# A change to a kernel

A Trainium2 kernel in raw Bass. Each change is traced through the code before it is run; then its result is given, and at the end why.

## The inputs

From the reference program:

~~~python
kernel_name = 'mk_sandwich_d2_jaxref_r8_f75e14'
~~~

The reference program's inputs, by name, type and shape:

~~~text
L0_attn_x: float32 [1, 2048, 256]
L0_attn_Wq: float32 [256, 2048]
L0_attn_Wk: float32 [256, 2048]
L0_attn_Wv: float32 [256, 2048]
L0_attn_Wo: float32 [2048, 256]
L0_attn_betas: float32 [1, 16, 1, 128]
L0_ffn_w_gate: float32 [1024, 256]
L0_ffn_w_up: float32 [1024, 256]
L0_ffn_w_down: float32 [256, 1024]
L1_attn_w_qkv: float32 [768, 256]
L1_attn_b_qkv: float32 [768]
L1_attn_w_out: float32 [256, 256]
L1_attn_b_out: float32 [256]
L1_ffn_gate_w: int32 [1024, 256]
L1_ffn_gate_scale: float32 [1024]
L1_ffn_up_w: int32 [1024, 256]
L1_ffn_up_scale: float32 [1024]
L1_ffn_down_w: int32 [256, 1024]
L1_ffn_down_scale: float32 [256]
~~~

## The kernel

This version passes the check below. Parts that the changes do not touch are left out, as marked.

~~~python
from contextlib import ExitStack
import concourse.bass as bass
from concourse import mybir
F32 = mybir.dt.float32
F32R = mybir.dt.float32r
BF16 = mybir.dt.bfloat16
I32 = mybir.dt.int32
ALU = mybir.AluOpType
ACT = mybir.ActivationFunctionType
AX_X = mybir.AxisListType.X
P = 128
D = 256
KD = D // P
T = 2048
TILES = T // P
CHUNK = 512
R = CHUNK // P
CHUNKS = T // CHUNK
# ... lines 19 to 21 left out
def reach(eng, sem, value):
    if isinstance(value, int) and value <= 0:
        return
    eng.wait_ge(sem, value)
def stand_alone(eng, passed):
    eng.sem_inc(passed, 1)
# ... lines 28 to 31 left out
def cols(n, width):
    return bass.ds(n * width, width)
class Mem:
# ... lines 35 to 42 left out
    def sb(self, name, shape, dt=F32):
        return self.ctx.enter_context(self.nc.sbuf_tensor(f"{self.phase}_{name}", shape, dt))
    def ps(self, name, shape, dt=F32):
        return self.ctx.enter_context(self.nc.psum_tensor(f"{self.phase}_{name}", shape, dt))
    def sem(self, name):
        self.sems.append(self.nc.alloc_semaphore(f"{self.phase}_{name}"))
        return self.sems[-1]
# ... lines 50 to 88 left out
    def __init__(self, m, core, name="turn"):
        self.core = core
        self.xn = m.sb(name + "_xn", [P, R, D])
        self.turned = m.ps(name + "_turned", [P, KD, CHUNK])
# ... lines 93 to 120 left out
        self.ident = m.sb("ident", [P, P])
    def hold_x(self, nc, ctx):
        self.x = Mem(nc, ctx, "core").sb("x", [P, TILES, D])
# ... lines 124 to 127 left out
def phase_input(nc, core, x_in):
    with ExitStack() as ctx:
# ... lines 130 to 141 left out
        def _(pool):
            pool.memset(core.ident[:], 0.0).then_inc(zeroed, 1)
            pool.wait_ge(zeroed, 1)
            pool.affine_select(out=core.ident[:], in_=core.ident[:], compare_op=ALU.not_equal, fill=1.0, base=0,
                               pattern=[[-1, P]], channel_multiplier=1).then_inc(ident_ready, 1)
# ... lines 147 to 170 left out
        self.core, self.bank_of = core, bank_of
# ... lines 172 to 190 left out
def phase_ffn(nc, core, name, w_gate, w_up, w_down, scales=None, out=None):
    ZERO_POINT = 128.0
    with ExitStack() as ctx:
# ... lines 194 to 221 left out
        stored = m.sem("stored")
# ... lines 223 to 230 left out
        for w, (src, hi, lo) in enumerate(((gate_src, gate_hi, gate_lo), (up_src, up_hi, up_lo))):
# ... lines 232 to 258 left out
        def _(pe):
# ... lines 260 to 273 left out
            def down(n, j):
# ... lines 275 to 277 left out
                for r in range(R):
                    at = slice(r * P, (r + 1) * P)
# ... lines 280 to 377 left out
HEADS = 16
DH = 128
SEG = 64
G = 4
# ... lines 382 to 390 left out
class Beat:
    def __init__(self, m, name, per=1):
        self.sem, self.per = m.sem(name), per
    def credit(self, eng):
        eng.sem_inc(self.sem, CREDIT)
    def at(self, n, m=None):
        return n * self.per + (CREDIT + (self.per if m is None else m))
    def wait(self, eng, n, m=None):
        eng.wait_ge(self.sem, self.at(n, m))
    def wait_alone(self, eng, passed, n, m=None):
        self.wait(eng, n, m)
        stand_alone(eng, passed)
    def wait_before(self, eng, n, back=1):
        eng.wait_ge(self.sem, n * self.per + (CREDIT + 1 - back))
def phase_memory_attention(nc, core, y_out, sigmoids, w_q, w_k, w_v, w_o, betas):
    with ExitStack() as ctx:
        m = Mem(nc, ctx, "mem")
        W = G * DH
# ... lines 409 to 426 left out
        probs = m.sb("probs", [P, G, P])
        row_max, neg_max = m.sb("row_max", [P, G]), m.sb("neg_max", [P, G])
        row_sum, inv_sum = m.sb("row_sum", [P, G]), m.sb("inv_sum", [P, G])
# ... lines 430 to 433 left out
        from_memory, weighted_memory, att = (m.sb(n, [P, W]) for n in ("from_memory", "weighted_memory", "att"))
# ... lines 435 to 438 left out
        out_ps = m.ps("out_ps", [P, W])
# ... lines 440 to 448 left out
        pool_passed, dve_passed = m.sem("pool_passed"), m.sem("dve_passed")
# ... lines 450 to 453 left out
        relued, exped = Beat(m, "relued", 4), Beat(m, "exped", 4)
# ... lines 455 to 458 left out
        max_ready, neg_ready = Beat(m, "max_ready"), Beat(m, "neg_ready")
# ... lines 460 to 469 left out
        KINDS = ("k", "q", "v", "k", "q", "v")
        EVEN, ODD = 0, 1
        Q_ROWS = {EVEN: slice(0, SEG), ODD: slice(SEG, P)}
        K_ROWS = {EVEN: slice(SEG, P), ODD: slice(0, SEG)}
# ... lines 474 to 476 left out
        class Pair:
            def __init__(self, g, i, b, p, kind):
# ... lines 479 to 481 left out
                ends = kind in ("switch", "last")
# ... lines 483 to 549 left out
        def _(pool):
            for s in (keyed, v_rest_ready, memory_weighted):
                s.credit(pool)
            def key_order(h, c, b, part):
                src, dst = ((core.xt_hi, keyed_hi[b]), (core.xt_lo, keyed_lo[b]))[part]
# ... lines 555 to 569 left out
            pool.affine_select(out=mask[:, 0:SEG], in_=mask[:, 0:SEG], compare_op=ALU.is_ge, fill=NEG, base=-SEG,
                               pattern=[[-1, SEG]], channel_multiplier=1).then_inc(mask_steps, 1)
            pool.affine_select(out=mask[:, SEG:P], in_=mask[:, SEG:P], compare_op=ALU.is_ge, fill=NEG, base=0,
                               pattern=[[-1, SEG]], channel_multiplier=1).then_inc(mask_steps, 1)
            pool.wait_ge(mask_steps, 3)
            pool.affine_select(out=mask[:, SEG:P], in_=mask[:, SEG:P], compare_op=ALU.is_ge, fill=NEG, base=SEG - 1,
                               pattern=[[0, SEG]], channel_multiplier=-1).then_inc(mask_steps, 1)
# ... lines 577 to 595 left out
        def _(pe):
            for s in (projected, scored, retrieved, updated, sigma_turned, probs_turned, att_turned, attended, y_ready):
                s.credit(pe)
            def unit(h, c, b, u):
# ... lines 600 to 608 left out
                kind, half = KINDS[u], u // 3
                w_h, w_l = hi["kqv".index(kind)], lo["kqv".index(kind)]
                if kind == "v":
                    at = slice(half * P, (half + 1) * P)
# ... lines 613 to 654 left out
            def update(n, seg):
# ... lines 656 to 658 left out
                rows = K_ROWS[seg]
# ... lines 660 to 729 left out
        def _(act):
# ... lines 731 to 737 left out
            def unit(h, b, u):
                projected.wait(act, h, u + 1)
                bank = proj_ps[:, u % 2, :]
                kind, half = KINDS[u], u // 3
# ... lines 742 to 745 left out
                dst = (k_t if kind == "k" else q_t)[b]
# ... lines 747 to 752 left out
            def retrieval(n, seg):
# ... lines 754 to 756 left out
                rows = Q_ROWS[seg]
                for h in range(G):
                    at = (h % 2) * (DH + 1)
# ... lines 760 to 777 left out
            for i in range(2):
                act.activation(o_hi[:, i * (HEADS // 2):(i + 1) * (HEADS // 2), :], raw_o[i], ACT.Copy).then_inc(o_hi_ready, 1)
            for u in range(UNITS):
                unit(0, 0, u)
            def pair(x):
# ... lines 783 to 789 left out
                act.activation(sigma_k[:], turn_ps[:], ACT.Copy).then_inc(sigma_k_ready.sem, 1)
# ... lines 791 to 806 left out
                act.activation(probs_t[:], turn_ps[:], ACT.Copy).then_inc(probs_t_ready.sem, 1)
# ... lines 808 to 814 left out
        def _(dve):
# ... lines 816 to 818 left out
            def split_weights(g, i):
                w_hi.wait(dve, g, i + 1)
                dve.tensor_tensor(lo[i][:], raw[i][:], hi[i][:].bitcast(F32), ALU.subtract).then_inc(w_lo.sem, 1)
            def unit(h, b, u):
                kind, half = KINDS[u], u // 3
# ... lines 824 to 826 left out
                exped.wait(dve, h, s + 1)
                heads = slice(2 * half, 2 * half + 2)
# ... lines 829 to 831 left out
                for seg in (EVEN, ODD):
                    to = 3 * seg if kind == "k" else 2 - seg
# ... lines 834 to 836 left out
                if kind == "k":
# ... lines 838 to 841 left out
                    dve.reduce_sum(z_step[b][:, heads, :, :].rearrange("p h t s -> p (h t) s"), keys,
                                   AX_X).then_inc(z_ready.sem, 1)
            def retrieval(x, seg):
                retrieved.wait(dve, x.n, seg + 1)
                dve.reciprocal(inv_den[:], read_ps[:, :, DH:2 * (DH + 1):DH + 1]).then_inc(den_ready.sem, 1)
                den_ready.wait(dve, x.n, seg + 1)
                rows = K_ROWS[seg]
                for h in range(G):
                    at = (h % 2) * (DH + 1)
# ... lines 851 to 857 left out
            def update(x, seg):
# ... lines 859 to 861 left out
                else:
                    dve.tensor_tensor(memory[:, :, 0:DH], memory[:, :, 0:DH], update_ps[:], ALU.subtract)
                    z = memory[:, :, DH]
                    dve.tensor_tensor(z, z, z_step[x.b][:, :, x.p, 1 - seg], ALU.add).then_inc(memory_ready.sem, 1)
            def score_max(n):
                scored.wait_alone(dve, dve_passed, n)
# ... lines 868 to 870 left out
                t.then_inc(max_ready.sem, 1)
                max_ready.wait(dve, n)
                dve.tensor_scalar(neg_max[:], row_max[:], -1.0, None, ALU.mult).then_inc(neg_ready.sem, 1)
# ... lines 874 to 882 left out
            def att_part(n, slot):
                att_hi_ready.wait(dve, n)
                columns = slice(slot * ROWS, (slot + 1) * ROWS)
                dve.tensor_tensor(att_lo[:, :, columns], turned_rows(), att_hi[:, :, columns].bitcast(F32),
                                  ALU.subtract).then_inc(att_lo_ready.sem, 1)
# ... lines 888 to 891 left out
            dve.tensor_scalar(beta_heads[:, 0, :], beta_heads[:, 0, :], 1.0, None, ALU.add).then_inc(beta_steps, 1)
            dve.wait_ge(beta_steps, 2)
            dve.reciprocal(beta_heads[:, 0, :], beta_heads[:, 0, :]).then_inc(beta_steps, 1)
            dve.wait_ge(beta_steps, 3)
            dve.tensor_scalar(beta_heads[:, 1, :], beta_heads[:, 0, :], -1.0, 1.0, ALU.mult, ALU.add).then_inc(beta_steps, 1)
            for i in range(2):
                dve.wait_ge(o_hi_ready, i + 1)
                part = slice(i * (HEADS // 2), (i + 1) * (HEADS // 2))
                dve.tensor_tensor(o_lo[:, part, :], raw_o[i], o_hi[:, part, :].bitcast(F32), ALU.subtract).then_inc(o_lo_ready, 1)
# ... lines 901 to 905 left out
            def pair(x):
# ... lines 907 to 925 left out
                dve.reciprocal(inv_sum[:], row_sum[:]).then_inc(inv_sum_ready.sem, 1)
# ... lines 927 to 932 left out
def phase_residual(nc, core, x_in, y_in, name):
    with ExitStack() as ctx:
# ... lines 935 to 941 left out
        def _(sp):
            for c in range(CHUNKS):
                for src, dst in ((y_in, y), (x_in[0], core.x)):
                    sp.dma_start(dst[:, c * R:(c + 1) * R, :],
                                 src[c * CHUNK:(c + 1) * CHUNK, :].rearrange("(a p) d -> p a d", p=P)).then_inc(loaded[c], 16)
        @block.vector
        def _(dve):
            def chunk(c):
# ... lines 950 to 955 left out
                dve.tensor_tensor(core.x_chunk(c), core.x_chunk(c), y_normed[:].rearrange("p a d -> p (a d)"),
                                  ALU.add).then_inc(x_updated, 1)
# ... lines 958 to 975 left out
H1 = 16
HD = 16
QB = (T // P)
TERMS = ((0, 0), (0, 1), (1, 0), (0, 2), (2, 0), (1, 1))
MAX_ROW = HD * len(TERMS)
STACK = MAX_ROW + 3
PARTS = 3
def phase_qkv(nc, core, values, w_qkv, b_qkv, q_parts, k_parts):
    NB = 3 * D // P
    QK = 4
    with ExitStack() as ctx:
        m = Mem(nc, ctx, "qkv")
        raw = m.sb("raw", [P, NB, D])
        w_hi, w_lo = m.sb("w_hi", [P, KD, NB * P], F32R), m.sb("w_lo", [P, KD, NB * P], F32R)
        bias = m.sb("bias", [P, NB])
        biased = m.sb("biased", [P, NB, CHUNK])
        rest = m.sb("rest", [P, QK, CHUNK])
        parts = m.sb("parts", [P, QK, PARTS, CHUNK], BF16)
        qkv_ps = m.ps("qkv_ps", [P, NB, CHUNK])
        v_ps = m.ps("v_ps", [P, 2, CHUNK])
        raw_loaded, bias_loaded = m.sem("raw_loaded"), m.sem("bias_loaded")
        projected, biased_ready = m.sem("projected"), m.sem("biased_ready")
# ... lines 998 to 1003 stand in the diff
        block = m.start()
        @block.sync
        def _(sp):
            sp.dma_start(raw[:], w_qkv.rearrange("(j p) n -> p j n", p=P)).then_inc(raw_loaded, 16)
            with nc.allow_non_contiguous_dma(reason="one bias per partition"):
                sp.dma_start(bias[:], b_qkv.rearrange("(j p) -> p j", p=P)).then_inc(bias_loaded, 16)
# ... lines 1010 to 1020 stand in the diff
            pe.wait_ge(turning.lo_ready, len(units))
            def turn_values(n, j):
                pe.wait_ge(biased_ready, NB * n + j + 1)
                reach(pe, v_copied, 2 * n + (j - QK) - 1)
                for r in range(R):
                    last = pe.transpose(v_ps[:, j - QK, r * P:(r + 1) * P], biased[:, j, r * P:(r + 1) * P], core.ident[:])
                last.then_inc(v_turned, 1)
            def chunk(n):
                for j in range(NB):
                    reach(pe, biased_ready, NB * n + j + 1 - NB)
                    for k in range(KD):
                        for i, (w, x) in enumerate(((w_hi, core.xt_hi), (w_hi, core.xt_lo), (w_lo, core.xt_hi))):
                            last = pe.matmul(qkv_ps[:, j, :], w[:, k, j * P:(j + 1) * P], x[:, k, cols(n, CHUNK)],
# ... lines 1034 to 1039 left out
        def _(dve):
            turning.dve(dve, units)
            dve.wait_ge(bias_loaded, 16)
            def chunk(n):
                for s in range(NB + 2):
                    if s < NB:
                        dve.wait_ge(projected, NB * n + s + 1)
                        if s < QK:
                            reach(dve, rest_ready, QK * n + s + 1 - QK)
                        else:
                            reach(dve, v_turned, 2 * n + (s - QK) + 1 - 2)
                        dve.tensor_scalar(biased[:, s, :], qkv_ps[:, s, :], bias[:, s:s + 1],
                                          HD ** -0.5 if s < 2 else 1.0, ALU.add, ALU.mult).then_inc(biased_ready, 1)
                    if 0 <= s - 1 < QK:
                        j = s - 1
                        dve.wait_ge(part0_ready, QK * n + j + 1)
                        dve.tensor_tensor(rest[:, j, :], biased[:, j, :], parts[:, j, 0, :], ALU.subtract).then_inc(rest_ready, 1)
                    if 0 <= s - 2 < QK:
                        j = s - 2
                        dve.wait_ge(part1_ready, QK * n + j + 1)
                        dve.tensor_tensor(parts[:, j, 2, :], rest[:, j, :], parts[:, j, 1, :], ALU.subtract).then_inc(part2_ready, 1)
            first_then_loop(dve, CHUNKS, chunk)
        @block.scalar
        def _(act):
            turning.act(act, units)
            def chunk(n):
# ... lines 1066 to 1072 stand in the diff
                        act.wait_ge(rest_ready, QK * n + j + 1)
                        act.activation(parts[:, j, 1, :], rest[:, j, :], ACT.Copy).then_inc(part1_ready, 1)
                for j in range(2):
                    act.wait_ge(v_turned, 2 * n + j + 1)
# ... lines 1077 to 1355 stand in the diff
        raw = m.sb("raw", [P, KD, D])
        w_hi, w_lo = m.sb("w_hi", [P, KD, D], F32R), m.sb("w_lo", [P, KD, D], F32R)
        bias = m.sb("bias", [P, D])
        att_hi, att_lo = m.sb("att_hi", [P, KD, CHUNK], F32R), m.sb("att_lo", [P, KD, CHUNK], F32R)
        y, y_normed = m.sb("y", [P, R, D]), m.sb("y_normed", [P, R, D])
        post, pre, turn = Stats(m, "post"), Stats(m, "pre"), Turn(m, core)
        att_ps, y_ps = m.ps("att_ps", [P, KD, CHUNK]), m.ps("y_ps", [P, R // 2, 2 * D])
        w_loaded, b_loaded = m.sem("w_loaded"), m.sem("b_loaded")
        att_chunk = m.sb("att_chunk", [P, R, D])
        att_staged, pool_passed = m.sem("att_staged"), m.sem("pool_passed")
# ... lines 1366 to 1371 left out
        def _(sp):
            sp.dma_start(raw[:], w_out.rearrange("(j p) n -> p j n", p=P)).then_inc(w_loaded, 16)
            sp.dma_start(bias[:], b_out.rearrange("(a n) -> a n", a=1).to_broadcast([P, D])).then_inc(b_loaded, 16)
        @block.tensor
        def _(pe):
            turning.pe(pe, units, lambda w: pe.wait_ge(w_loaded, 16))
            pe.wait_ge(turning.lo_ready, len(units))
            def chunk(c):
                reach(pe, att_lo_ready, KD * c)
                for k in range(KD):
                    for r in range(R):
                        last = pe.transpose(att_ps[:, k, r * P:(r + 1) * P], att_chunk[:, r, k * P:(k + 1) * P], core.ident[:])
# ... lines 1384 to 1386 left out
                for r in range(R):
                    at = slice(r * P, (r + 1) * P)
# ... lines 1389 to 1399 left out
        def _(pool):
            def chunk(c):
                reach(pool, att_turned, KD * c)
                stand_alone(pool, pool_passed)
                pool.tensor_copy(att_chunk[:], att[:, cols(c, R), :]).then_inc(att_staged, 1)
            first_then_loop(pool, CHUNKS, chunk)
        @block.scalar
        def _(act):
            turning.act(act, units)
            def chunk(c):
                reach(act, projected, c)
                for k in range(KD):
                    act.wait_ge(att_turned, KD * c + k + 1)
                    act.activation(att_hi[:, k, :], att_ps[:, k, :], ACT.Copy).then_inc(att_hi_ready, 1)
# ... lines 1414 to 1418 left out
        def _(dve):
            turning.dve(dve, units)
            dve.wait_ge(b_loaded, 16)
            def chunk(c):
                for k in range(KD):
                    dve.wait_ge(att_hi_ready, KD * c + k + 1)
                    dve.tensor_tensor(att_lo[:, k, :], att_ps[:, k, :], att_hi[:, k, :].bitcast(F32),
                                      ALU.subtract).then_inc(att_lo_ready, 1)
                dve.wait_ge(projected, c + 1)
                for r in range(R):
                    last = dve.tensor_tensor(y[:, r, :], y_ps[:, r // 2, (r % 2) * D:(r % 2 + 1) * D], bias[:], ALU.add)
# ... lines 1430 to 1435 left out
                dve.tensor_tensor(core.x_chunk(c), core.x_chunk(c), y_normed[:].rearrange("p a d -> p (a d)"),
                                  ALU.add).then_inc(x_updated, 1)
                dve.wait_ge(x_updated, c + 1)
                pre.dve_variance(dve, core.x_tile(c), c)
                pre.dve_rstd(dve, c)
                pre.dve_normalise(dve, lambda r: turn.xn[:, r, :], core.x_tile(c)).then_inc(turn.xn_ready, 1)
                turn.dve_lo(dve, c, c)
# ... lines 1443 to 1451 stand in the diff
        core = Core(nc, ctx)
        phase_input(nc, core, x)
        phase_memory_attention(nc, core, memory_att, sigmoids, w_q, w_k, w_v, w_o, betas)
        core.hold_x(nc, ctx)
        phase_residual(nc, core, x, memory_att, "res0")
        phase_ffn(nc, core, "ffn0", w_gate0, w_up0, w_down0)
# ... lines 1458 to 1464 stand in the diff
        "L0_ffn_w_gate", "L0_ffn_w_up", "L0_ffn_w_down",
        "L1_attn_w_qkv", "L1_attn_b_qkv", "L1_attn_w_out", "L1_attn_b_out",
        "L1_ffn_gate_w", "L1_ffn_gate_scale", "L1_ffn_up_w", "L1_ffn_up_scale", "L1_ffn_down_w", "L1_ffn_down_scale"]
def kernel(**inputs):
# ... lines 1469 to 1474 left out
    for name in _INS:
        a = np.ascontiguousarray(inputs[name])
        arrays[name] = a
        args.append(nc.dram_tensor(name, a.shape, mybir.dt.from_np(a.dtype), kind="ExternalInput").ap())
    out = nc.dram_tensor("out", (1, T, D), F32, kind="ExternalOutput").ap()
# ... lines 1480 to 1482 left out
~~~

## The check

Each version is built for the chip and then run in the instruction-level simulator with its race detector on. The run must end, and the outputs must be finite and agree with the reference within bounds. A version can fail by a data race, a semaphore race, a deadlock, NaN or inf, wrong values, a read of memory that it has not written, or a refusal by the build. The simulator fills memory that was never written with NaN and refuses most reads of bytes that still belong to an earlier tile.

## Change 1, to the kernel above

~~~diff
--- before.py
+++ after.py
@@ -998,6 +998,7 @@
         part0_ready, rest_ready, part1_ready, part2_ready = (m.sem(s) for s in ("part0_ready", "rest_ready", "part1_ready", "part2_ready"))
         stored = [m.sem(f"stored{j}") for j in range(QK)]
         v_turned, v_copied = m.sem("v_turned"), m.sem("v_copied")
+        STORES = (16 * PARTS, 16 * PARTS, 16, 16)
         turning = TurnWeights(m, core, lambda u: v_ps[:, u % 2, :])
         units = [([raw[:, j, k * P:(k + 1) * P] for j in range(j0, j0 + 3)], w_hi[:, k, j0 * P:(j0 + 3) * P],
                   w_lo[:, k, j0 * P:(j0 + 3) * P], 0) for k in range(KD) for j0 in (0, 3)]
@@ -1010,11 +1011,16 @@
             with sp.Fori(0, CHUNKS) as n:
                 for j in range(QK):
                     sp.wait_ge(part2_ready, QK * n + j + 1)
-                    dst = (q_parts, q_parts, k_parts, k_parts)[j]
-                    rows = slice((j % 2) * P, (j % 2 + 1) * P)
-                    sp.dma_start(dst[:, rows, cols(n, CHUNK)].rearrange("a p n -> p a n"), parts[:, j, :, :]).then_inc(stored[j], 16)
+                    if j < 2:
+                        heads = slice(j * (H1 // 2), (j + 1) * (H1 // 2))
+                        for part in range(PARTS):
+                            sp.dma_start(q_parts[part, :, bass.ds(n, 1), heads, :].rearrange("d c h n -> (c h) d n"),
+                                         parts[:, j, part, :]).then_inc(stored[j], 16)
+                    else:
+                        rows = slice((j % 2) * P, (j % 2 + 1) * P)
+                        sp.dma_start(k_parts[:, rows, cols(n, CHUNK)].rearrange("a p n -> p a n"), parts[:, j, :, :]).then_inc(stored[j], 16)
             for j in range(QK):
-                sp.wait_ge(stored[j], 16 * CHUNKS)
+                sp.wait_ge(stored[j], STORES[j] * CHUNKS)
         @block.tensor
         def _(pe):
             turning.pe(pe, units, lambda w: pe.wait_ge(raw_loaded, 16))
@@ -1066,7 +1072,7 @@
                 for s in range(QK + 1):
                     if s < QK:
                         act.wait_ge(biased_ready, NB * n + s + 1)
-                        reach(act, stored[s], 16 * n)
+                        reach(act, stored[s], STORES[s] * n)
                         act.activation(parts[:, s, 0, :], biased[:, s, :], ACT.Copy).then_inc(part0_ready, 1)
                     if s > 0:
                         j = s - 1
@@ -1077,279 +1083,240 @@
                     act.activation(values[:, cols(n, R), j * P:(j + 1) * P], v_ps[:, j, :].rearrange("p (a d) -> p a d", a=R),
                                    ACT.Copy).then_inc(v_copied, 1)
             first_then_loop(act, CHUNKS, chunk)
-def phase_attention(nc, core, att, values, q_parts, k_parts, max_parts):
+def phase_attention(nc, core, att, values, q_parts, k_parts):
     GROUPS1 = H1 // G
     with ExitStack() as ctx:
         m = Mem(nc, ctx, "att")
-        q_stack = m.sb("q_stack", [P, 2, G, T], BF16)
+        q_stack = m.sb("q_stack", [P, 2, CHUNKS, G, CHUNK], BF16)
         k_stack = m.sb("k_stack", [P, 2, G, T], BF16)
-        v_ones = m.sb("v_ones", [P, QB, G, 2 * HD])
+        v_ones = m.sb("v_ones", [P, 2, QB, G, 2 * HD])
         probs = m.sb("probs", [P, 2, 2, 2, CHUNK])
         causal = m.sb("causal", [P, P])
         masked = m.sb("masked", [P, 2, P])
-        maxima = m.sb("maxima", [P, G, QB, 5])
-        neg_max, row_max = m.sb("neg_max", [P, G * QB]), m.sb("row_max", [P, G * QB])
-        max_rest = m.sb("max_rest", [G * QB, 2, P])
-        max_split = m.sb("max_split", [G * QB, PARTS, P], BF16)
+        maxima = m.sb("maxima", [P, CHUNKS, G * R, 5])
+        neg_max, row_max = m.sb("neg_max", [P, G * R]), m.sb("row_max", [P, G * R])
+        max_rest = m.sb("max_rest", [G * R, 2, P])
+        max_split = m.sb("max_split", [G * R, PARTS, P], BF16)
         out_t = m.sb("out_t", [P, CHUNK])
         inv_sum = m.sb("inv_sum", [P, R, G])
         keyed_ps = m.ps("keyed_ps", [P, 2, 2, CHUNK])
         rows_ps = m.ps("rows_ps", [P, 2, CHUNK])
         out_ps = m.ps("out_ps", [P, CHUNK])
         misc_ps = m.ps("misc_ps", [P, CHUNK])
-        E_STEPS = [(c, kb) for c in range(CHUNKS) for kb in range(R * (c + 1))]
-        M_STEPS = [(c, r, kc) for c in range(CHUNKS) for r in range(R) for kc in range(c + 1)]
-        NS = len(E_STEPS)
-        N_DIAGONAL = CHUNKS * R
-        assert len(M_STEPS) == NS
-        stacks_loaded = Beat(m, "stacks_loaded", 16 * 2 * len(TERMS))
-        max_loaded = Beat(m, "max_loaded", 16)
-        max_stored = Beat(m, "max_stored", 16)
-        v_ones_ready = Beat(m, "v_ones_ready")
-        rows_scored, rows_reduced = Beat(m, "rows_scored", NS * G), Beat(m, "rows_reduced", NS * G)
-        max_ready, neg_max_ready, max_turned = Beat(m, "max_ready"), Beat(m, "neg_max_ready"), Beat(m, "max_turned")
-        split_steps, max_split_ready = Beat(m, "split_steps", 4), Beat(m, "max_split_ready")
-        keyed_scored, exped = Beat(m, "keyed_scored", NS * 2), Beat(m, "exped", NS * 2)
-        triangled = Beat(m, "triangled", N_DIAGONAL * 2)
-        weighted = Beat(m, "weighted", NS)
-        out_copied, out_turned, inv_ready, out_ready = (Beat(m, s, CHUNKS) for s in ("out_copied", "out_turned", "inv_ready", "out_ready"))
+        E_STEPS = [(g, c, kb) for g in range(GROUPS1) for c in range(CHUNKS) for kb in range(R * (c + 1))]
+        M_STEPS = [(g, c, r, kc) for g in range(GROUPS1) for c in range(CHUNKS) for r in range(R) for kc in range(c + 1)]
+        STEPS = len(E_STEPS)
+        assert len(M_STEPS) == STEPS
+        OF_GROUP = STEPS // GROUPS1
+        LEAD = OF_GROUP // 2
+        TURNS = STEPS + LEAD + 4
+        ends = [s for s in range(STEPS) if s + 1 == STEPS or E_STEPS[s][:2] != E_STEPS[s + 1][:2]]
+        diagonals = [s for s, (g, c, kb) in enumerate(E_STEPS) if kb >= R * c]
+        misc_uses = [[(what, ends.index(s)) for what, s in (("max", t - 1), ("out", t - 2 - LEAD)) if s in ends]
+                     for t in range(TURNS)]
+        uses_before = [sum(len(u) for u in misc_uses[:t]) for t in range(TURNS)]
+        stacks_loaded = [m.sem(f"stacks_loaded{i}") for i in range(2)]
+        STACKS = 16 * 2 * len(TERMS)
+        max_loaded = m.sem("max_loaded")
+        v_ones_ready = m.sem("v_ones_ready")
+        rows_scored, rows_reduced = m.sem("rows_scored"), m.sem("rows_reduced")
+        max_ready, neg_max_ready, max_turned = m.sem("max_ready"), m.sem("neg_max_ready"), m.sem("max_turned")
+        split_steps, max_split_ready = m.sem("split_steps"), m.sem("max_split_ready")
+        keyed_scored, exped = m.sem("keyed_scored"), m.sem("exped")
+        triangled = m.sem("triangled")
+        weighted = m.sem("weighted")
+        out_copied, out_turned, inv_ready, out_ready = (m.sem(s) for s in ("out_copied", "out_turned", "inv_ready", "out_ready"))
+        misc_read = m.sem("misc_read")
         prepared, ones_rows = m.sem("prepared"), m.sem("ones_rows")
-        pool_passed, dve_passed, pe_passed = m.sem("pool_passed"), m.sem("dve_passed"), m.sem("pe_passed")
-        slot = lambda g: g % 2
         block = m.start()
-        def passes(eng, prologue, group):
-            prologue(0)
-            with eng.Fori(0, GROUPS1 - 1) as g:
-                group(g, False)
-            group(GROUPS1 - 1, True)
+        def off_of(s):
+            g, c, kb = E_STEPS[s]
+            return max(0, kb - R * c) * P
         @block.sync
         def _(sp):
-            stacks_loaded.credit(sp), max_loaded.credit(sp), max_stored.credit(sp)
             def load_stacks(g):
-                if not (isinstance(g, int) and g == 0):
-                    weighted.wait_before(sp, g - 1)
-                for stack, src, which in ((q_stack, q_parts, 0), (k_stack, k_parts, 1)):
-                    for t, term in enumerate(TERMS):
-                        rows = src[term[which], cols(g, G * HD), :].rearrange("(h d) n -> d h n", d=HD)
-                        sp.dma_start(stack[t * HD:(t + 1) * HD, bass.ds(slot(g), 1), :, :].rearrange("d a h n -> d (a h) n"),
-                                     rows).then_inc(stacks_loaded.sem, 16)
-            def move_max(g):
-                max_split_ready.wait(sp, g)
-                sp.dma_start(max_parts.rearrange("a r n -> r a n"), max_split[:]).then_inc(max_stored.sem, 16)
-                max_stored.wait(sp, g)
-                sp.dma_start(q_stack[MAX_ROW:STACK, bass.ds(slot(g), 1), :, :].rearrange("d a h n -> d (a h n)"),
-                             max_parts.rearrange("a r n -> a (r n)")).then_inc(max_loaded.sem, 16)
-            def prologue(g):
-                load_stacks(0)
-                move_max(0)
-            def group(g, last):
-                if not last:
+                for t, (q_part, k_part) in enumerate(TERMS):
+                    at = slice(t * HD, (t + 1) * HD)
+                    sp.dma_start(q_stack[at, g % 2, :, :, :].rearrange("d c h n -> d c (h n)"),
+                                 q_parts[q_part, :, :, g * G:(g + 1) * G, :].rearrange("d c h n -> d c (h n)")
+                                 ).then_inc(stacks_loaded[g % 2], 16)
+                    sp.dma_start(k_stack[at, g % 2, :, :],
+                                 k_parts[k_part, g * G * HD:(g + 1) * G * HD, :].rearrange("(h d) n -> d h n", d=HD)
+                                 ).then_inc(stacks_loaded[g % 2], 16)
+            load_stacks(0)
+            load_stacks(1)
+            for k, end in enumerate(ends):
+                g, c, kb = E_STEPS[end]
+                sp.wait_ge(max_split_ready, k + 1)
+                for part in range(PARTS):
+                    sp.dma_start(q_stack[MAX_ROW + part:MAX_ROW + part + 1, g % 2, c, :, :].rearrange("a h n -> a (h n)"),
+                                 max_split[:, part, :]).then_inc(max_loaded, 16)
+                if c == CHUNKS - 1 and g >= 1 and g + 1 < GROUPS1:
+                    sp.wait_ge(weighted, OF_GROUP * g)
                     load_stacks(g + 1)
-                    move_max(g + 1)
-            passes(sp, prologue, group)
+            sp.wait_ge(max_loaded, 16 * PARTS * len(ends))
         @block.gpsimd
         def _(pool):
-            v_ones_ready.credit(pool), triangled.credit(pool)
             pool.memset(k_stack[MAX_ROW:P, :, :, :], 1.0).then_inc(ones_rows, 1)
             pool.wait_ge(ones_rows, 1)
             pool.memset(causal[:], 0.0).then_inc(prepared, 1)
-            pool.memset(v_ones[:], 0.0).then_inc(prepared, 1)
             pool.memset(maxima[:], NEG).then_inc(prepared, 1)
-            pool.wait_ge(prepared, 3)
+            pool.wait_ge(prepared, 2)
             pool.affine_select(out=causal[:], in_=causal[:], compare_op=ALU.is_ge, fill=NEG, base=0,
                                pattern=[[-1, P]], channel_multiplier=1).then_inc(prepared, 1)
-            pool.memset(v_ones[:, :, :, HD:HD + 1], 1.0).then_inc(prepared, 1)
+            pool.memset(v_ones[:], 0.0).then_inc(prepared, 1)
+            pool.wait_ge(prepared, 4)
+            pool.memset(v_ones[:, :, :, :, HD:HD + 1], 1.0).then_inc(prepared, 1)
             pool.wait_ge(prepared, 5)
-            def group(g):
-                weighted.wait_before(pool, g)
-                stand_alone(pool, pool_passed)
-                pool.tensor_copy(v_ones[:, :, :, 0:HD], values[:, :, cols(g, G * HD)].rearrange("p b (h d) -> p b h d", d=HD)
-                                 ).then_inc(v_ones_ready.sem, 1)
-                d = 0
-                for s, (c, kb) in enumerate(E_STEPS):
-                    r = kb - R * c
-                    if r < 0:
-                        continue
-                    for hp in range(2):
-                        exped.wait_alone(pool, pool_passed, g, 2 * s + hp + 1)
-                        block_ = probs[:, s % 2, hp, :, r * P:(r + 1) * P]
-                        pool.affine_select(out=block_, in_=block_, compare_op=ALU.is_ge, fill=0.0, base=0,
-                                           pattern=[[0, 2], [1, P]], channel_multiplier=-1).then_inc(triangled.sem, 1)
-            with pool.Fori(0, GROUPS1) as g:
-                group(g)
+            def gather_values(g):
+                reach(pool, weighted, OF_GROUP * (g - 1))
+                pool.tensor_copy(v_ones[:, g % 2, :, :, 0:HD],
+                                 values[:, :, g * G * HD:(g + 1) * G * HD].rearrange("p b (h d) -> p b h d", d=HD)
+                                 ).then_inc(v_ones_ready, 1)
+            gather_values(0)
+            gather_values(1)
+            for s in diagonals:
+                g, c, kb = E_STEPS[s]
+                if g >= 1 and g + 1 < GROUPS1 and (c, kb) == (1, R):
+                    gather_values(g + 1)
+                for hp in range(2):
+                    pool.wait_ge(exped, 2 * s + hp + 1)
+                    block_ = probs[:, s % 2, hp, :, off_of(s):off_of(s) + P]
+                    pool.affine_select(out=block_, in_=block_, compare_op=ALU.is_ge, fill=0.0, base=0,
+                                       pattern=[[0, 2], [1, P]], channel_multiplier=-1).then_inc(triangled, 1)
         @block.tensor
         def _(pe):
-            for s in (rows_scored, max_turned, keyed_scored, weighted, out_turned):
-                s.credit(pe)
             pe.wait_ge(ones_rows, 1)
-            def stack_at(stack, rows, g, h, at, size):
-                return stack[0:rows, bass.ds(slot(g), 1), h, at:at + size].rearrange("k a n -> k (a n)")
-            def row_scores(g, s):
-                c, r, kc = M_STEPS[s]
+            def row_scores(s, heads):
+                if s >= STEPS:
+                    return
+                g, c, r, kc = M_STEPS[s]
+                if s % OF_GROUP == 0 and heads.start == 0:
+                    pe.wait_ge(stacks_loaded[g % 2], STACKS * (g // 2 + 1))
                 width = CHUNK if kc < c else (r + 1) * P
+                for h in heads:
+                    reach(pe, rows_reduced, G * s + h - 1)
+                    pe.matmul(rows_ps[:, h % 2, 0:width], q_stack[0:MAX_ROW, g % 2, c, h, r * P:(r + 1) * P],
+                              k_stack[0:MAX_ROW, g % 2, h, kc * CHUNK:kc * CHUNK + width], start=True, stop=True).then_inc(rows_scored, 1)
+            def key_scores(s, hp):
+                if not 0 <= s < STEPS:
+                    return
+                g, c, kb = E_STEPS[s]
+                if kb == 0 and hp == 0:
+                    pe.wait_ge(max_loaded, 16 * PARTS * (CHUNKS * g + c + 1))
+                reach(pe, exped, 2 * (s - 1) + hp + 1)
+                for a in range(2):
+                    h = 2 * hp + a
+                    last = pe.matmul(keyed_ps[:, hp, a, off_of(s):CHUNK], k_stack[0:STACK, g % 2, h, kb * P:(kb + 1) * P],
+                                     q_stack[0:STACK, g % 2, c, h, off_of(s):CHUNK], start=True, stop=True)
+                last.then_inc(keyed_scored, 1)
+            def weigh(s):
+                if not 0 <= s < STEPS:
+                    return
+                g, c, kb = E_STEPS[s]
+                pe.wait_ge(exped, 2 * s + 2)
+                if s in diagonals:
+                    pe.wait_ge(triangled, 2 * diagonals.index(s) + 2)
+                if kb == 0:
+                    reach(pe, out_copied, CHUNKS * g + c)
+                    pe.wait_ge(v_ones_ready, g + 1)
                 for h in range(G):
-                    rows_reduced.wait_before(pe, g, 0 - (G * s + h) + 2)
-                    pe.matmul(rows_ps[:, h % 2, 0:width], stack_at(q_stack, MAX_ROW, g, h, (R * c + r) * P, P),
-                              stack_at(k_stack, MAX_ROW, g, h, kc * CHUNK, width), start=True, stop=True).then_inc(rows_scored.sem, 1)
-            def turn_max(g):
-                neg_max_ready.wait(pe, g)
-                out_turned_free(g)
-                stand_alone(pe, pe_passed)
-                pe.transpose(misc_ps[0:G * QB, 0:P], neg_max[:], core.ident[:]).then_inc(max_turned.sem, 1)
-            def out_turned_free(g):
-                out_ready.wait_before(pe, g)
-            def key_scores(g, s):
-                c, kb = E_STEPS[s]
-                off = max(0, kb - R * c) * P
-                for hp in range(2):
-                    exped.wait_before(pe, g, 2 - (2 * s + hp))
-                    for a in range(2):
-                        last = pe.matmul(keyed_ps[:, hp, a, off:CHUNK], stack_at(k_stack, STACK, g, 2 * hp + a, kb * P, P),
-                                         stack_at(q_stack, STACK, g, 2 * hp + a, c * CHUNK + off, CHUNK - off),
-                                         start=True, stop=True)
-                    last.then_inc(keyed_scored.sem, 1)
-            def weigh(g, s, d):
-                c, kb = E_STEPS[s]
-                off = max(0, kb - R * c) * P
-                exped.wait(pe, g, 2 * s + 2)
-                if kb >= R * c:
-                    triangled.wait(pe, g, 2 * (R * c + kb - R * c) + 2)
-                if kb == 0:
-                    out_copied.wait_before(pe, g, 1 - c)
-                for h in range(G):
-                    last = pe.matmul(out_ps[2 * HD * h:2 * HD * (h + 1), off:CHUNK], v_ones[:, kb, h, :],
-                                     probs[:, s % 2, h // 2, h % 2, off:CHUNK], start=(kb == 0), stop=(kb == R * (c + 1) - 1),
+                    last = pe.matmul(out_ps[2 * HD * h:2 * HD * (h + 1), off_of(s):CHUNK], v_ones[:, g % 2, kb, h, :],
+                                     probs[:, s % 2, h // 2, h % 2, off_of(s):CHUNK], start=(kb == 0), stop=(kb == R * (c + 1) - 1),
                                      tile_position=(0, 2 * HD * h))
-                last.then_inc(weighted.sem, 1)
-            def turn_out(g, c):
-                out_copied.wait(pe, g, c + 1)
-                out_ready.wait_before(pe, g, 1 - c)
-                if c == 0:
-                    split_steps.wait(pe, g)
+                last.then_inc(weighted, 1)
+            def turn_max(k):
+                pe.wait_ge(neg_max_ready, k + 1)
+                pe.transpose(misc_ps[0:G * R, 0:P], neg_max[:], core.ident[:]).then_inc(max_turned, 1)
+            def turn_out(k):
+                pe.wait_ge(out_copied, k + 1)
                 for r in range(R):
                     last = pe.transpose(misc_ps[:, r * P:(r + 1) * P], out_t[:, r * P:(r + 1) * P], core.ident[:])
-                last.then_inc(out_turned.sem, 1)
-            def prologue(g):
-                stacks_loaded.wait(pe, 0)
-                for s in range(NS):
-                    row_scores(0, s)
-                turn_max(0)
-            def group(g, last):
-                v_ones_ready.wait(pe, g)
-                max_loaded.wait(pe, g)
-                if not last:
-                    stacks_loaded.wait(pe, g + 1)
-                pending = None
-                for s, (c, kb) in enumerate(E_STEPS):
-                    key_scores(g, s)
-                    if not last:
-                        row_scores(g + 1, s)
-                    if s > 0:
-                        weigh(g, s - 1, None)
-                    if pending is not None and kb == 1:
-                        turn_out(g, pending)
-                        pending = None
-                    if kb == R * (c + 1) - 1:
-                        pending = c
-                weigh(g, NS - 1, None)
-                turn_out(g, CHUNKS - 1)
-                if not last:
-                    turn_max(g + 1)
-            passes(pe, prologue, group)
+                last.then_inc(out_turned, 1)
+            for t in range(TURNS):
+                e = t - LEAD
+                key_scores(e, 0)
+                row_scores(t, range(0, 1))
+                key_scores(e, 1)
+                row_scores(t, range(1, 3))
+                weigh(e - 1)
+                row_scores(t, range(3, 4))
+                for i, (what, k) in enumerate(misc_uses[t]):
+                    reach(pe, misc_read, uses_before[t] + i)
+                    turn_max(k) if what == "max" else turn_out(k)
         @block.scalar
         def _(act):
-            exped.credit(act), out_copied.credit(act)
-            def copy_out(g, c):
-                weighted.wait(act, g, sum(R * (x + 1) for x in range(c + 1)))
-                out_turned.wait_before(act, g, 1 - c)
-                act.activation(out_t[:], out_ps[:], ACT.Copy).then_inc(out_copied.sem, 1)
-            def group(g):
-                pending = None
-                for s, (c, kb) in enumerate(E_STEPS):
-                    off = max(0, kb - R * c) * P
+            for s in range(STEPS + 2):
+                if s < STEPS:
+                    off = off_of(s)
                     for hp in range(2):
-                        keyed_scored.wait(act, g, 2 * s + hp + 1)
+                        act.wait_ge(keyed_scored, 2 * s + hp + 1)
                         if hp == 0:
-                            weighted.wait_before(act, g, 2 - s)
+                            reach(act, weighted, s - 1)
                         act.activation(probs[:, s % 2, hp, :, off:CHUNK], keyed_ps[:, hp, :, off:CHUNK],
-                                       ACT.Exp).then_inc(exped.sem, 1)
-                    if pending is not None:
-                        copy_out(g, pending)
-                        pending = None
-                    if kb == R * (c + 1) - 1:
-                        pending = c
-                copy_out(g, CHUNKS - 1)
-            with act.Fori(0, GROUPS1) as g:
-                group(g)
+                                       ACT.Exp).then_inc(exped, 1)
+                if s - 1 in ends:
+                    k = ends.index(s - 1)
+                    act.wait_ge(weighted, s)
+                    reach(act, out_turned, k)
+                    act.activation(out_t[:], out_ps[:], ACT.Copy).then_inc(out_copied, 1)
         @block.vector
         def _(dve):
-            for s in (rows_reduced, max_ready, neg_max_ready, split_steps, max_split_ready, inv_ready, out_ready):
-                s.credit(dve)
-            dve.wait_ge(prepared, 5)
-            def reduce_rows(g, s):
-                c, r, kc = M_STEPS[s]
+            dve.wait_ge(prepared, 3)
+            def reduce_rows(s):
+                g, c, r, kc = M_STEPS[s]
                 for h in range(G):
-                    rows_scored.wait(dve, g, G * s + h + 1)
-                    if kc == c and r == 0:
-                        stand_alone(dve, dve_passed)
-                    ps, to = rows_ps[:, h % 2, :], maxima[:, h, R * c + r, :]
+                    dve.wait_ge(rows_scored, G * s + h + 1)
+                    ps, to = rows_ps[:, h % 2, :], maxima[:, c, h * R + r, :]
                     if kc < c:
-                        last = dve.reduce_max(to[:, kc:kc + 1], ps, AX_X)
+                        last = dve.reduce_max(to[:, kc + 1:kc + 2], ps, AX_X)
                     else:
                         if r > 0:
-                            dve.reduce_max(to[:, kc:kc + 1], ps[:, 0:r * P], AX_X)
+                            dve.reduce_max(to[:, kc + 1:kc + 2], ps[:, 0:r * P], AX_X)
                         last = dve.tensor_tensor_reduce(masked[:, h % 2, :], ps[:, r * P:(r + 1) * P], causal[:], 1.0, NEG,
-                                                        ALU.add, ALU.max, to[:, 4:5])
-                    last.then_inc(rows_reduced.sem, 1)
-            def finish_max(g):
-                rows_reduced.wait(dve, g)
-                dve.reduce_max(row_max[:], maxima[:].rearrange("p h b s -> p (h b) s"), AX_X).then_inc(max_ready.sem, 1)
-                max_ready.wait(dve, g)
-                dve.tensor_scalar(neg_max[:], row_max[:], -1.0, None, ALU.mult).then_inc(neg_max_ready.sem, 1)
-            def split_max(g):
-                max_turned.wait(dve, g)
-                max_stored.wait_before(dve, g, 16 - 15)
-                turned = misc_ps[0:G * QB, 0:P]
-                dve.tensor_copy(max_split[:, 0, :], turned).then_inc(split_steps.sem, 1)
-                split_steps.wait(dve, g, 1)
-                dve.tensor_tensor(max_rest[:, 0, :], turned, max_split[:, 0, :], ALU.subtract).then_inc(split_steps.sem, 1)
-                split_steps.wait(dve, g, 2)
-                dve.tensor_copy(max_split[:, 1, :], max_rest[:, 0, :]).then_inc(split_steps.sem, 1)
-                split_steps.wait(dve, g, 3)
-                dve.tensor_tensor(max_rest[:, 1, :], max_rest[:, 0, :], max_split[:, 1, :], ALU.subtract).then_inc(split_steps.sem, 1)
-                split_steps.wait(dve, g, 4)
-                dve.tensor_copy(max_split[:, 2, :], max_rest[:, 1, :]).then_inc(max_split_ready.sem, 1)
-            def divide(g, c):
-                out_turned.wait(dve, g, c + 1)
+                                                        ALU.add, ALU.max, to[:, 0:1])
+                    last.then_inc(rows_reduced, 1)
+            def finish_max(s):
+                k, c = ends.index(s), M_STEPS[s][1]
+                dve.wait_ge(rows_reduced, G * (s + 1))
+                dve.reduce_max(row_max[:], maxima[:, c, :, 0:c + 2], AX_X).then_inc(max_ready, 1)
+                dve.wait_ge(max_ready, k + 1)
+                dve.tensor_scalar(neg_max[:], row_max[:], -1.0, None, ALU.mult).then_inc(neg_max_ready, 1)
+            def split_max(k):
+                STEPS_OF = 4
+                dve.wait_ge(max_turned, k + 1)
+                reach(dve, max_loaded, 16 * PARTS * k)
+                turned = misc_ps[0:G * R, 0:P]
+                dve.tensor_copy(max_split[:, 0, :], turned).then_inc(split_steps, 1)
+                dve.wait_ge(split_steps, STEPS_OF * k + 1)
+                dve.tensor_tensor(max_rest[:, 0, :], turned, max_split[:, 0, :], ALU.subtract).then_inc(split_steps, 1)
+                dve.wait_ge(split_steps, STEPS_OF * k + 2)
+                dve.tensor_copy(max_split[:, 1, :], max_rest[:, 0, :]).then_inc(split_steps, 1)
+                dve.wait_ge(split_steps, STEPS_OF * k + 3)
+                dve.tensor_tensor(max_rest[:, 1, :], max_rest[:, 0, :], max_split[:, 1, :], ALU.subtract).then_inc(split_steps, 1)
+                dve.wait_ge(split_steps, STEPS_OF * k + 4)
+                dve.tensor_copy(max_split[:, 2, :], max_rest[:, 1, :]).then_inc(max_split_ready, 1)
+                dve.wait_ge(max_split_ready, k + 1)
+            def divide(k):
+                g, c, kb = E_STEPS[ends[k]]
+                dve.wait_ge(out_turned, k + 1)
                 turned = misc_ps[:].rearrange("p (r h d) -> p r h d", r=R, h=G)
-                dve.reciprocal(inv_sum[:], turned[:, :, :, HD]).then_inc(inv_ready.sem, 1)
-                inv_ready.wait(dve, g, c + 1)
+                dve.reciprocal(inv_sum[:], turned[:, :, :, HD]).then_inc(inv_ready, 1)
+                dve.wait_ge(inv_ready, k + 1)
                 for r in range(R):
-                    out = att[:, R * c + r, cols(g, G * HD)].rearrange("p (h d) -> p h d", h=G)
+                    out = att[:, R * c + r, g * G * HD:(g + 1) * G * HD].rearrange("p (h d) -> p h d", h=G)
                     last = dve.tensor_tensor(out, turned[:, r, :, 0:HD],
                                              inv_sum[:, r, :].unsqueeze(2).to_broadcast([P, G, HD]), ALU.mult)
-                last.then_inc(out_ready.sem, 1)
-            def prologue(g):
-                for s in range(NS):
-                    reduce_rows(0, s)
-                finish_max(0)
-                split_max(0)
-            def group(g, last):
-                pending = None
-                for s, (c, kb) in enumerate(E_STEPS):
-                    if not last:
-                        reduce_rows(g + 1, s)
-                    if pending is not None and kb == 3:
-                        divide(g, pending)
-                        pending = None
-                    if kb == R * (c + 1) - 1:
-                        pending = c
-                if not last:
-                    finish_max(g + 1)
-                divide(g, CHUNKS - 1)
-                if not last:
-                    split_max(g + 1)
-            passes(dve, prologue, group)
+                last.then_inc(out_ready, 1)
+                dve.wait_ge(out_ready, k + 1)
+            for t in range(TURNS + 1):
+                if t < STEPS:
+                    reduce_rows(t)
+                    if t in ends:
+                        finish_max(t)
+                for what, k in misc_uses[t - 1] if t > 0 else ():
+                    split_max(k) if what == "max" else divide(k)
+                    dve.sem_inc(misc_read, 1)
 def phase_attention_out(nc, core, att, w_out, b_out):
     with ExitStack() as ctx:
         m = Mem(nc, ctx, "out")
@@ -1443,9 +1410,8 @@
             first_then_loop(dve, CHUNKS, chunk)
 def build(nc, x, w_q, w_k, w_v, w_o, betas, w_gate0, w_up0, w_down0, w_qkv, b_qkv, w_out, b_out,
           w_gate1, gate_scale, w_up1, up_scale, w_down1, down_scale, out):
-    q_parts = nc.dram_tensor("q_parts", [PARTS, D, T], BF16, kind="Internal").ap()
+    q_parts = nc.dram_tensor("q_parts", [PARTS, HD, CHUNKS, H1, CHUNK], BF16, kind="Internal").ap()
     k_parts = nc.dram_tensor("k_parts", [PARTS, D, T], BF16, kind="Internal").ap()
-    max_parts = nc.dram_tensor("max_parts", [PARTS, G * QB, P], BF16, kind="Internal").ap()
     memory_att = nc.dram_tensor("memory_att", [T, D], F32, kind="Internal").ap()
     sigmoids = nc.dram_tensor("sigmoids", [HEADS, 2, DH], F32, kind="Internal").ap()
     with ExitStack() as ctx:
@@ -1458,7 +1424,7 @@
         mixed = ctx.enter_context(nc.sbuf_tensor("mixed", [P, TILES, D], F32))
         with nc.sbuf_tensor("values", [P, TILES, D], F32) as values:
             phase_qkv(nc, core, values, w_qkv, b_qkv, q_parts, k_parts)
-            phase_attention(nc, core, mixed, values, q_parts, k_parts, max_parts)
+            phase_attention(nc, core, mixed, values, q_parts, k_parts)
         phase_attention_out(nc, core, mixed, w_out, b_out)
         phase_ffn(nc, core, "ffn1", w_gate1, w_up1, w_down1, scales=(gate_scale, up_scale, down_scale), out=out)
 _INS = ["L0_attn_x", "L0_attn_Wq", "L0_attn_Wk", "L0_attn_Wv", "L0_attn_Wo", "L0_attn_betas",
~~~

### Trace

1. Hunks in order.
 - Hunk 1 adds `STORES = (48, 48, 16, 16)`.
 - Hunk 2: each q store becomes three DMAs into a re-laid `q_parts`. The final wait on `stored[j]` uses `STORES[j] * CHUNKS`.
 - Hunk 3: the scalar engine's wait on `stored[s]` uses `STORES[s] * n`.
 - Hunk 4 rewrites `phase_attention`. `q_stack` becomes [P,2,4,4,512], `v_ones` gets two slots, and `maxima` is regrouped by chunk. `Beat` gives way to plain semaphores, and four groups are unrolled into one pipeline with `LEAD`, `TURNS`, `ends` and `misc_uses`. `max_parts` goes away: the max rows move from SBUF to SBUF.
 - Hunks 5 and 6 change the `q_parts` shape, drop `max_parts` and shorten the call.

2. q store. Can `stored[0]` mix chunks? Chunk n issues three DMAs after `sp.wait_ge(part2_ready, QK * n + j + 1)`. The scalar engine's part 0 for chunk n waits for 48·n: 0, 48, 96, 144. The DMAs of chunk n need part 2 of chunk n, which comes after that wait, so at most 48·n can be in the count then. The value therefore requires every DMA of all earlier chunks; the Trainium skill's DMA page says only the full count means the data landed. The final wait is 48·4 = 192. Closed.

3. Layout. Source partition p of `parts[:, j, part, :]` is row 128j + p, which is head 8j + p//16, dimension p%16. The destination `"d c h n -> (c h) d n"` over 8 heads walks heads, then 16 dimensions, then 512 columns, in the same order. The element counts agree (8·16·512 = 128·512), though the shapes differ as [8,16,512] against [128,512]. Whether the builder minds is not shown. The max DMA has the same form: [1,2048] from [16,128]. Its row order h·4 + r, then 128 columns, equals h·512 + n, so the placement is right.

4. Space. `v_ones` grows from 16·4·32·4 = 8 KiB to 16 KiB per partition. `q_stack` stays 2·4·4·512·2 = 32 KiB, and `maxima` stays 1280 B. The growth is 8 KiB, and the full total cannot be formed from the printed lines.

5. Constants. GROUPS1 = 16/4 = 4. Steps per group are 4+8+12+16 = 40, so STEPS = 160, OF_GROUP = 40, LEAD = 20, TURNS = 184. `ends` = 3, 11, 23, 39, 43, 51, 63, 79, 83, and so on. Thus index 3 is step 39 (g 0, c 3) and index 7 is step 79 (g 1, c 3). `M_STEPS` has the same group and chunk boundaries.

6. First trips. At t=0 the PE runs `row_scores(0, range(0, 1))`, which waits for `stacks_loaded[0]` at STACKS = 16·2·6 = 192. `load_stacks(0)` gives 12 DMAs of 16 = 192, issued without a wait. At t=4, `misc_uses[4]` holds ("max", 0), since t−1 = 3 is in `ends`. The PE turns the maximum at the end of turn 4, after `row_scores(4, ...)`. DVE at its turn 5 runs `reduce_rows(5)` and then `split_max(0)`. The PE's `row_scores(5)` needs only `rows_reduced`, while the `misc_read` wait applies to the next use. `key_scores(0, 0)` at t=20 needs `max_loaded` 48, supplied by SP after `max_split_ready` 1. This moves.

7. Group 1 start, t=40. `row_scores(40, range(0, 1))` waits for `stacks_loaded[1]` at 192·(1//2+1) = 192. `load_stacks(1)` is also issued up front, before any max move, so the wait is met. The turn of max index 3 follows in the same turn 40, after the row scores. Nothing in those scores depends on it.

8. Group 2 start, t=80. Is the load of group 2 issued in time? `row_scores(80, range(0, 1))` has g = 2, 80 % 40 = 0 and `heads.start == 0`, so the PE executes `pe.wait_ge(stacks_loaded[g % 2], STACKS * (g // 2 + 1))`, value 384. `load_stacks(0)` brought 192. The only other source is `load_stacks(2)`, called by SP at `c == CHUNKS - 1 and g >= 1 and g + 1 < GROUPS1` with g = 1, which is index 7. In that iteration SP first meets `sp.wait_ge(max_split_ready, k + 1)`, value 8.

9. Who raises `max_split_ready` to 8? Only `split_max(7)` on DVE, one increment per index. It begins with `dve.wait_ge(max_turned, k + 1)`, value 8. That comes from the PE's `turn_max(7)`. With t−1 = 79, `misc_uses[80]` contains ("max", 7), and the loop that executes it stands after all three `row_scores` calls of turn 80. So the PE reaches `turn_max(7)` only after the 384 wait, an earlier instruction in its own stream.

10. Can anything escape that cycle? The wait stands in the PE stream between `key_scores(60, 0)` and `turn_max(7)`, and a wait in an engine's stream stops what follows it. SP is one stream too: the group 2 load cannot pass its `max_split_ready` wait. DVE at turn 80 would run `reduce_rows(80)`, which waits for `rows_scored` 321; the PE has not issued it, so DVE blocks even before `split_max(7)`. The cycle PE → SP → DVE → PE is closed. No timing changes it, because each link is a count that only the next party can supply.

11. Is the other load condition harmless? After that point SP needs `weighted` ≥ 40. By the end of t=79 the PE has issued `weigh(58)`, so 59 would have been met. The fault lies in the `max_split_ready` wait standing ahead of the load in SP's order, not in the slot-reuse wait.

12. Races before t=80. `max_loaded`: `split_max(k)` waits for 48·k before overwriting `max_split`, so DMAs of two indices never overlap and 48·(k+1) means index k landed. `probs` slot s%2 is rewritten after `reach(act, weighted, s - 1)`, which covers step s−2. `misc_ps` is reused after `misc_read`, incremented after DVE waits on `max_split_ready` or `out_ready`. `rows_ps` bank h%2 is reused after `rows_reduced` G·s+h−1, the reduction two uses back. `keyed_ps[:, hp]` is rewritten after the matching exp. `out_ps` at kb = 0 waits for `out_copied`. No unordered pair appears.

13. `dve.wait_ge(prepared, 3)` could be met by the causal select or by the later `v_ones` memset. Both are Pool instructions and the select comes first. The Trainium skill's GPSIMD page has each core take N+1 after its share of N, and completion needs all cores, so the third increment is the select's. `prepared` 4 guards the ones memset, and 5 guards the gather.

14. Unwritten data. `maxima` column 0 is written by the diagonal step and columns 1..c by earlier key blocks. Column c+1 at r = 0 keeps NEG from the memset. `reduce_max` over 0:c+2 reads only these. `k_stack` rows 96 to 98 are ones from the memset, and `q_stack` rows 96 to 98 arrive before `key_scores`. No NaN source is visible.

15. Weighing. The DMA shape mismatch rests on unseen builder behaviour and is only possible. The cycle at turn 80 is certain on every schedule: the PE waits for group 2's stacks, SP holds that load behind the maximum of group 1's last chunk, and that maximum is turned by the PE only afterwards. Nothing earlier was found to fail, so the forecast is that the run stops with the three engines waiting on one another.

Verdict before the run: it deadlocks (chance of passing: 3 in 100).

### Result

The version deadlocked.

~~~text
DeadlockException: Deadlock detected!
simulate(): machine quiescent with 30 timeline(s) still parked — deadlock:
  core 0 I-18414: parked on SemWait { wait: SyncWait { sync_type: semaphore, id: 126, ant_name: Some("att_max_split_ready"), wait_mode: sem_ge_imm, wait_value: Some(8), wait_reg: None }, receive_overhead_ns: 0 }
  core 0 I-18593: parked on SemWait { wait: SyncWait { sync_type: semaphore, id: 128, ant_name: Some("att_exped"), wait_mode: sem_ge_imm, wait_value: Some(122), wait_reg: None }, receive_overhead_ns: 35 }
  core 0 I-20152: parked on SemWait { wait: SyncWait { sync_type: semaphore, id: 116, ant_name: Some("att_stacks_loaded0"), wait_mode: sem_ge_imm, wait_value: Some(384), wait_reg: None }, receive_overhead_ns: 12 }
[cut]
~~~

## Trying a fix

Steps 8 to 10 found it: `att_stacks_loaded0` 384 is the PE's wait for group 2, `att_max_split_ready` 8 is SP's at index 7, and `att_exped` 122 is Pool's at step 60. The load must precede SP's index 7 wait, so it moves to the end of index 6.

~~~diff
--- before.py
+++ after.py
@@ -1152,5 +1152,5 @@
                     sp.dma_start(q_stack[MAX_ROW + part:MAX_ROW + part + 1, g % 2, c, :, :].rearrange("a h n -> a (h n)"),
                                  max_split[:, part, :]).then_inc(max_loaded, 16)
-                if c == CHUNKS - 1 and g >= 1 and g + 1 < GROUPS1:
+                if c == CHUNKS - 2 and g >= 1 and g + 1 < GROUPS1:
                     sp.wait_ge(weighted, OF_GROUP * g)
                     load_stacks(g + 1)
~~~

SP now loads groups 2 and 3 after indices 6 and 10. Their waits, `weighted` 40 and 80, are met in turns 60 and 100, before the PE needs the stacks at 80 and 120. Those waits also keep the slot's old readers ahead of the load. No count or space changes. No two `misc_uses` share a turn, so no second cycle shows there. The remaining risk is a fault in the unreached later turns or the final comparison. Chance of passing: 84 in 100.

The patched version passed the check.

The pass confirms that loading groups 2 and 3 after indices 6 and 10 breaks the cycle, and that the later turns raise no fault in the check; the patched version was not run on a chip. The patch cures the fault and gives up no part of the change. The load keeps its `weighted` wait and adds none; it only follows the DMAs of index 6 or 10 in SP's stream.

## Why change 1 failed

The code decides the rule: a wait holds back what follows it in its own stream. Before the change, SP's `group` called `load_stacks(g + 1)` ahead of `move_max(g + 1)`, so no wait for a maximum of the PE's current pass stood before the load. A chip would hang too (not run); the Trainium skill's hang page lists unsatisfiable waits as a cause.

The trace in hindsight. The forecast was right, and steps 8 to 10 decided it.

Step 4 is slightly off: "The growth is 8 KiB" leaves out `neg_max` and `row_max`, which shrink from 256 to 64 bytes each, so the printed tiles grow by 8192 − 384 = 7808 bytes.

Step 3 left the DMA shapes to unseen builder behaviour. The failing version got past the build, and the patched version keeps the same DMAs and gives right values, so that doubt is settled, as is the space doubt of step 4. The passing run also raised nothing against the orders in steps 12 to 14.

To carry over. When a load shares one engine's stream with other waits, take the load's first consumer and check that no wait ahead of the load needs, directly or through other engines, work that the consumer's engine issues only after its own wait for that load.
